# A change to a kernel

A Trainium2 kernel in raw Bass. Each change is traced through the code before it is run; then its result is given, and at the end why.

## The inputs

From the reference program:

~~~python
kernel_name = 'mk_gnn_preln_d1_gnn_r8_93fdd7'
_drawn_inputs = setup_inputs
def setup_inputs(seed: int=0):
    np.random.seed(seed)
    _w = jnp.asarray
    def _rec_inputs():
        import jax
        import jax.numpy as jnp
        _gk = jax.random.key(seed)
        x = -0.000202 + 1 * jax.random.normal(jax.random.fold_in(_gk, 1), (6250, 128), jnp.float32)
        _s = jax.random.randint(jax.random.fold_in(_gk, 2), (100000,), 0, 6250, jnp.int32)
        _d = jax.random.randint(jax.random.fold_in(_gk, 3), (100000,), 0, 6250, jnp.int32)
        _loop = jnp.arange(6250, dtype=jnp.int32)
        src = jnp.concatenate([_s, _d, _loop])
        dst = jnp.concatenate([_d, _s, _loop])
        _o = jnp.argsort(dst, stable=True)
        src = src[_o]
        dst = dst[_o]
        edge_type_3 = jax.random.randint(jax.random.fold_in(_gk, 12), (206250,), 0, 3, jnp.int32)
        node_type_3 = jax.random.randint(jax.random.fold_in(_gk, 13), (6250,), 0, 3, jnp.int32)
        return (x, src, dst, edge_type_3, node_type_3)
    x, src, dst, edge_type_3, node_type_3 = _rec_inputs()
    def _L0_gnn_setup():
        import jax, jax.numpy as jnp
        import numpy as np
        N_NODES = 6250
        N_EDGES = 100000
        D = 128
        T = 3
        NODE_IN = D + T * D
        key = jax.random.key(seed)
        ks = jax.random.split(key, 8)
        scale = 0.05
        return {'node_feature': jax.random.normal(ks[0], (N_NODES, D), jnp.float32), 'W_e': jax.random.normal(ks[1], (T, D, D), jnp.float32) * scale, 'b_e': jnp.zeros((T, D), jnp.float32), 'W_n': jax.random.normal(ks[2], (T, D, NODE_IN), jnp.float32) * scale, 'b_n': jnp.zeros((T, D), jnp.float32), 'edge_src': jax.random.randint(ks[3], (N_EDGES,), 0, N_NODES, jnp.int32), 'edge_dst': jax.random.randint(ks[4], (N_EDGES,), 0, N_NODES, jnp.int32), 'edge_type': jax.random.randint(ks[5], (N_EDGES,), 0, T, jnp.int32), 'node_type': jax.random.randint(ks[6], (N_NODES,), 0, T, jnp.int32)}
    _L0_gnn_all = _L0_gnn_setup()
    _L0_gnn_in = {k: v for k, v in _L0_gnn_all.items() if k in ('W_e', 'b_e', 'W_n', 'b_n')}
    del _L0_gnn_all
    return {'x': x, 'src': src, 'dst': dst, 'edge_type_3': edge_type_3, 'node_type_3': node_type_3, 'L0_gnn_W_e': _L0_gnn_in['W_e'], 'L0_gnn_b_e': _L0_gnn_in['b_e'], 'L0_gnn_W_n': _L0_gnn_in['W_n'], 'L0_gnn_b_n': _L0_gnn_in['b_n']}
def setup_inputs(seed=0):
    import zlib
    import numpy as np
    out = dict(_drawn_inputs(seed))
    spreads = {'L0_gnn_b_e': (0.0, 0.1), 'L0_gnn_b_n': (0.0, 0.1)}
    factors = {}
    for name, (base, spread) in spreads.items():
        noise = np.random.default_rng([zlib.crc32(name.encode()), seed]).standard_normal(out[name].shape)
        drawn = base * np.exp(spread * noise) if base else spread * noise
        out[name] = jnp.asarray(drawn.astype(out[name].dtype))
    for name, factor in factors.items():
        out[name] = (out[name] * factor).astype(out[name].dtype)
    return out
~~~

## The kernel

This version passes the check below. Parts that the changes do not touch are left out, as marked.

~~~python
import concourse.bass as bass
from concourse import mybir
from contextlib import ExitStack
F32 = mybir.dt.float32
I32 = mybir.dt.int32
BF16 = mybir.dt.bfloat16
F16 = mybir.dt.float16
ALU = mybir.AluOpType
ACT = mybir.ActivationFunctionType
AX_X = mybir.AxisListType.X
P = 128
T = 3
EPS = 1e-5
TPG = 4
GE = TPG * P
UN = 4
HN = 8
CHUNKS = (8, 24)
# ... lines 19 to 35 stand in the diff
MC = 7
SLOPE = 15.5
SLACK = 64
AHEAD = 72
def build(nc, x, src, dst, etype, ntype, w_e, b_e, w_n, b_n, out):
    N, D = x.shape
    E = src.shape[0]
    NB = -(-N // P)
    NF = N // P
    NR = N - NF * P
    NR16 = NR // 16 * 16
# ... lines 47 to 67 stand in the diff
    own_hT = nc.dram_tensor("own_hT", [NB, D, P], F32, kind="Internal").ap()
    D0, D1 = 1, NS - 8
    DENSE = [("build", k) for k in range(BG)]
# ... lines 71 to 75 left out
    EARLY = BG
    SIZE = {"build": 2, "prod": 3, "finish": 9}
    def dealt(finishing):
# ... lines 79 to 81 left out
        hand, at, room = {}, EARLY, 0.0
        for s in steps:
# ... lines 84 to 86 left out
                room -= SIZE[DENSE[z][0]]
                z += 1
            hand[s], at = DENSE[at:z], z
# ... lines 90 to 100 stand in the diff
            fin.append(max(ready[i] + 1, fin[-1] + 2 if fin else 0))
        return at, last, ready, order, fin
# ... lines 103 to 109 left out
    ADD_S, ADD_D, THROUGH = [], [], []
    n = 0
    for s in range(STEPS):
        if s < NS:
            n += 1
# ... lines 115 to 121 stand in the diff
        return [q for q in range(NQ) if LAST[q] + 1 == s]
    def turns_of(s):
        return [q for q in range(NQ) if LAST[q] + 1 == s]
# ... lines 125 to 141 left out
    with ExitStack() as ctx:
        def sb(name, shape, dt=F32):
            return ctx.enter_context(nc.sbuf_tensor(name, shape, dt))
        def sem(name):
            return ctx.enter_context(nc.semaphore(name))
        acc = sb("acc", [P, T, NA])
        nodes = acc[:, :, LEFT:LEFT + NB * P]
        flat = acc[:, :, :].rearrange("p t n -> p (t n)")
        mem = sb("mem", [P, NB * 3 * D // 2])
# ... lines 151 to 168 stand in the diff
                  for a in range(2)]
# ... lines 170 to 179 stand in the diff
        mid = sb("mid", [P, GB])
        bound = sb("bound", [P, GB])
        all_ok = sb("all_ok", [P, 1])
# ... lines 183 to 192 stand in the diff
        bias_p = spare[0:3, 3 * TD:5 * TD].rearrange("t (k o) -> t k o", k=2)
        bias_h = spare[0:3, 5 * TD:6 * TD].bitcast(BF16).rearrange("t (k o) -> t k o", k=2)
# ... lines 195 to 219 left out
        made = work[:, MC * D:MC * D + MC * 3 * D // 2].bitcast(BF16).rearrange("p (h v d) -> p h v d", h=MC, v=3)
        hT_own = work[:, 3 * MC * D:3 * MC * D + 4 * D].rearrange("p (s d) -> p s d", s=4)
# ... lines 222 to 228 stand in the diff
        psE = ps[4:6]
        psS = ps[0]
        psI = ps[1]
        psB = ps[2:5]
        psQ = ps[5:7]
        psF = ps[7]
        edges_in = sem("edges_in")
# ... lines 236 to 241 left out
        consts = sem("consts")
# ... lines 243 to 245 left out
        pads = sem("pads")
# ... lines 247 to 258 left out
        turn_t = sem("turn_t")
        turn_a = sem("turn_a")
        turn_d = sem("turn_d")
# ... lines 262 to 264 left out
        acc_zero = sem("acc_zero")
# ... lines 266 to 287 left out
        dhot_ok = sem("dhot_ok")
        d_build = sem("d_build")
        d_count = sem("d_count")
        d_prod = sem("d_prod")
        d_sum = sem("d_sum")
        d_turn = sem("d_turn")
# ... lines 294 to 324 left out
        SETS = "AAAAAADDDADADDA"
        IDX, LOW, KEY, PAIR, OK, TYP = 4, 6, 7, 9, 13, 14
# ... lines 327 to 334 stand in the diff
            return i % 2 == 0 or i < SHARED
        def set_sem(m):
            e = SETS[m]
            return turn_a if e == "A" else turn_d, SETS[:m + 1].count(e)
        block = ctx.enter_context(nc.Block())
        @block.sync
        def _(sp):
            for c in range(3):
                a, b = CUTS[c], min(CUTS[c + 1], NF)
                sp.dma_start(xb[:, a * D:b * D],
                             x[a * P:b * P, :].rearrange("(b p) d -> p b d", p=P)).then_inc(x_in[c], 16)
# ... lines 346 to 365 stand in the diff
                sp.dma_start(own_hT[i, :, :], hT[:, i % HN, :]).then_inc(hT_out[i % HN], 16)
                sp.wait_ge(tab_msg[i % UN], i // UN + 1)
                sp.dma_start(table[i * P:(i + 1) * P, :], msg[:, i % UN, :]).then_inc(tab_out[i % UN], 16)
                for k in range(i, min(i + 1, EDGE_LOADS)):
                    load_edges(k)
            for s in range(HN):
                sp.wait_ge(hT_out[s], 16 * len(range(s, NB, HN)))
            for s in range(UN):
                sp.wait_ge(tab_out[s], ROWS_OUT[s])
            def load_planes(m):
                if m >= 3:
                    sp.wait_ge(m_low, m - 2)
# ... lines 378 to 427 left out
            for a in range(4):
                sp.wait_ge(o_st[a], 16 * len(range(a, NB, 4)))
        @block.gpsimd
        def _(pool):
            pool.iota(iota_p, [[1, P]], base=0, channel_multiplier=0,
                      allow_small_or_imprecise_dtypes=True).then_inc(consts, 1)
# ... lines 434 to 448 stand in the diff
                pool.wait_ge(h_ok, CHUNKS[0] + k + 1)
                a = 5 * EW + k * GE
# ... lines 451 to 459 stand in the diff
            for g in range(NS):
                if g >= SLOTS:
                    pool.wait_ge(grp_mm, g - (SLOTS - 1))
                for u in range(TPG):
# ... lines 464 to 466 left out
                    ).then_inc(landed[g % SLOTS], 16)
            pool.wait_ge(ctl_ok, 1)
            rest = pool.value_load(flag[0:1, 0:1], min_val=0, max_val=1)
            with pool.If(rest > 0):
                pool.wait_ge(d_prod, NQ * MC)
                pool.wait_ge(grp_mm, NS)
                pool.wait_ge(d_build, 2 * NQ * BG)
                pool.iota(fb_iw, [[1, TD]], base=1, channel_multiplier=0,
                          allow_small_or_imprecise_dtypes=True).then_inc(fb_iota, 1)
                turns = pool.alloc_register("turns")
                pool.reg_mov(turns, 1)
                with pool.Fori(0, G) as r:
                    pool.wait_ge(fb_go, pool.snap(turns, min_val=1))
# ... lines 480 to 486 left out
        def _(pe):
            n = [0]
            def weight(a):
                if n[0] >= 2:
# ... lines 491 to 499 stand in the diff
                weight(we_raw[:, t, :])
            def tr(i):
                pe.wait_ge(h_ok, i + 1)
                pe.transpose(psT[i % 2][:, 0:P], h[:, i % UN, :], ident[:, :]).then_inc(h_t, 1)
# ... lines 504 to 516 left out
            def turn(m, n, cols):
                if m >= 2:
# ... lines 519 to 524 stand in the diff
                for b in range(n):
                    t = pe.matmul(psE[m % 2][0:1, b * P:(b + 1) * P], col(b), ident[:, :], start=True, stop=True)
                t.then_inc(turn_t, 1)
            def part(u):
                return slice(u * P, (u + 1) * P)
            pe.wait_ge(w_c, n[0])
            tr(0)
            for i in range(NB):
# ... lines 533 to 535 left out
                if i in TURN_AT:
# ... lines 537 to 545 left out
                    elif m < KEY:
                        pe.wait_ge(low_ok, 1)
                        row(m, GB, lambda b: lo[:, b:b + 1])
# ... lines 549 to 560 stand in the diff
            turn(TYP, 1, lambda t: nt_f)
            for k in range(UN):
                pe.wait_ge(tab_msg[k], len(range(k, NB, UN)))
            pe.wait_ge(*set_sem(OK))
            pe.wait_ge(*set_sem(TYP))
            def gathered(s):
                pe.wait_ge(landed[s % SLOTS], 16 * TPG * (s // SLOTS + 1))
                pe.wait_ge(hot_ok, s + 1)
                if s >= 1:
                    pe.wait_ge(acc_add, ADD_S[s - 1])
                to = psS[:, 0:T * WG].rearrange("p (t w) -> p t w", t=T)
                for u in range(TPG):
                    m = pe.matmul(to[:, :, OFF[u]:OFF[u] + WS], rows[:, s % SLOTS, u, :],
# ... lines 574 to 591 stand in the diff
                if c == 0:
                    pe.wait_ge(d_count, 2 * BG * (q + 1))
                    if q >= 2:
                        pe.wait_ge(acc_add, ADD_D[q - 2])
                if q == 0:
                    pe.wait_ge(m_low, c + 1)
# ... lines 598 to 611 stand in the diff
                if j >= 1:
                    pe.wait_ge(fin_ok, j)
# ... lines 614 to 663 left out
        def _(act):
# ... lines 665 to 683 left out
            def copy_t(i):
# ... lines 685 to 688 left out
                act.copy(hT[:, i % HN, :], psT[i % 2][:, 0:P]).then_inc(hT_ok, 1)
# ... lines 690 to 694 left out
            def take(m):
                act.wait_ge(turn_t, m + 1)
# ... lines 697 to 706 stand in the diff
            for t in range(T):
                weight(weT[:, t * D:(t + 1) * D], P)
            act.wait_ge(norm_ok, 1)
            norm(0)
            for i in range(NB):
                if i + 1 < NB:
                    if i + 1 in DEVIATE:
                        deviations(DEVIATE.index(i + 1) + 1)
                    if i + 1 in CHUNKS:
                        act.wait_ge(norm_ok, CHUNKS.index(i + 1) + 2)
# ... lines 717 to 723 left out
            act.wait_ge(turn_t, TYP + 1)
            act.copy(ntT[:, :], psE[TYP % 2][:, 0:NB]).then_inc(turn_a, 1)
            def counted(i):
# ... lines 727 to 737 stand in the diff
            def plane_mid(m):
                act.wait_ge(m_rest, m + 1)
                act.copy(planes[:, m * MC:(m + 1) * MC, 1, :], st[m % 3][:, :, :]).then_inc(m_mid, 1)
            def kept_top(k):
# ... lines 742 to 746 left out
                act.copy(made[:, :, 0, :], raw[:, :, :]).then_inc(k_top, 1)
# ... lines 748 to 810 left out
        def _(dve):
            c = [0]
            def link(ins):
                c[0] += 1
                ins.then_inc(dv, 1)
                dve.wait_ge(dv, c[0])
# ... lines 817 to 828 left out
            def three_rows(b, to):
                part, top = bias_p, bias_h
# ... lines 831 to 869 left out
            half = (CUTS[2] + CUTS[3]) // 2
            chunk_stats(CUTS[2], half, False)
# ... lines 872 to 923 stand in the diff
            iota_n = psI[:, 0:P]
            iota_b = iota_n[:, 0:T * WS].unsqueeze(1).to_broadcast(shape)
            def hot(s):
                if s >= 4:
                    dve.wait_ge(grp_mm, s - 3)
                dve.tensor_tensor(onehot[:, s % 4, :, :], iota_b, key[:, s, :].unsqueeze(2).to_broadcast(shape),
                                  ALU.is_equal).then_inc(hot_ok, 1)
# ... lines 931 to 945 stand in the diff
            def take_low():
# ... lines 947 to 965 stand in the diff
            take_low()
            take_key(0)
            relu(SHARED + 6)
            take_key(1)
            dve.wait_ge(turn_a, 1)
            own = wnT[:, 0, :].rearrange("p (t o) -> p t o", t=T)
# ... lines 972 to 977 left out
            dve.wait_ge(turn_a, SETS[:PAIR + 1].count("A"))
            dve.wait_ge(turn_d, SETS[:PAIR + 2].count("D"))
# ... lines 980 to 985 stand in the diff
            link(dve.tensor_reduce(rest_row[:, :], psE[OK % 2][0:1, 0:P], AX_X, ALU.min))
# ... lines 987 to 995 stand in the diff
                dve.tensor_tensor(there, sums_, there, ALU.add).then_inc(acc_add, 1)
            def add(s):
# ... lines 998 to 1016 stand in the diff
                dve.tensor_tensor(st[m % 3][:, :, :], st[m % 3][:, :, :], planes[:, m * MC:(m + 1) * MC, 0, :],
                                  ALU.subtract).then_inc(m_rest, 1)
            def plane_low(m):
                dve.wait_ge(m_mid, m + 1)
                dve.tensor_tensor(planes[:, m * MC:(m + 1) * MC, 2, :], st[m % 3][:, :, :],
                                  planes[:, m * MC:(m + 1) * MC, 1, :], ALU.subtract).then_inc(m_low, 1)
            def kept_rest(k):
                dve.wait_ge(k_top, k + 1)
                dve.tensor_tensor(raw[:, :, :], raw[:, :, :], made[:, :, 0, :], ALU.subtract).then_inc(k_rest, 1)
            def kept_low(k):
                dve.wait_ge(k_mid, k + 1)
                dve.tensor_tensor(made[:, :, 2, :], raw[:, :, :], made[:, :, 1, :], ALU.subtract).then_inc(k_low, 1)
            def finish(j):
# ... lines 1030 to 1032 left out
                for t in range(T):
                    if t:
                        dve.wait_ge(fin_part, (T - 1) * j + t)
                    dve.scalar_tensor_tensor(out=xr[:, j % 4, :], in0=psF[:, t * D:(t + 1) * D], scalar=mask[:, t, i:i + 1],
                                             in1=xr[:, j % 4, :], op0=ALU.mult, op1=ALU.add).then_inc(
                                                 fin_part if t < T - 1 else fin_ok, 1)
            assert (NB - 2) % 2 == 1 and T * WS <= P
            dve.wait_ge(hT_ok, NB - 1)
# ... lines 1041 to 1047 stand in the diff
            plane_rest(1)
            plane_low(0)
# ... lines 1050 to 1052 left out
            plane_low(2)
            dve.wait_ge(turn_a, SETS.count("A"))
            for t in range(T):
                m = dve.tensor_scalar(mask[:, t, :], ntT[:, :], float(t), None, ALU.is_equal)
            link(m)
            dve.wait_ge(acc_zero, ZEROES + 5 * EW // GE)
            for s in range(STEPS):
                if s + 1 < NS:
                    hot(s + 1)
                coming = [i for kind, i in pieces(s + 1) if kind == "build"]
                for i in coming[:1]:
                    dense_hot(i)
# ... lines 1065 to 1148 left out
~~~

## The check

Each version is built for the chip and then run in the instruction-level simulator with its race detector on. The run must end, and the outputs must be finite and agree with the reference within bounds. A version can fail by a data race, a semaphore race, a deadlock, NaN or inf, wrong values, a read of memory that it has not written, or a refusal by the build. The simulator fills memory that was never written with NaN and refuses most reads of bytes that still belong to an earlier tile.

## Change 1, to the kernel above

~~~diff
--- before.py
+++ after.py
@@ -19,17 +19,27 @@
 DEVIATE = (7, 18)
 FAR = 1 << 20
 PAD_TYPE = -8000000
-BATCHES = 25
-BG = 6
+BATCHES = 23
+BW = 3
+BG = 2 * BW
+WT = 9
+WE = WT * P
 SLOTS = 6
 OFF = (0, 3, 9, 11)
 WID = (8, 8, 7, 9)
 WS = 9
 MID = 9
-LEFT = 12
 WG = 20
-HB = 50
-HH = HB // 2
+D_OFF = (0, 4, 8, 12, 18, 21, 25, 28, 31)
+D_WID = (9, 8, 8, 7, 6, 8, 8, 9, 9)
+D_WS = 9
+D_MID = 18
+MT = 4
+SL = 40
+PC = 10
+OWN = ((0, 1, 2, 3), (5, 6, 7, 8))
+LEFT = 20
+HB = 49
 HOTS = 3
 WIDE = 8
 WAKE = 10
@@ -47,21 +57,26 @@
     G = -(-E // GE)
     GF = E // GE
     ER = E - GF * GE
-    GB = -(-G // P)
     TD = T * D
-    ND = BATCHES * BG
-    NS = G - ND
-    GD = NS
+    NW = BATCHES * BW
+    GD = -(-(E - NW * WE) // GE)
+    NS = GD
+    E0 = GD * GE
+    WF = (E - E0) // WE
+    WR = E - E0 - WF * WE
     NQ = T * BATCHES
-    NA = LEFT + NB * P + WG
+    NA = LEFT + NB * P + SL
     NP = D // P + T
-    EW = GB * GE
     SB_ = 2
-    FIRST = (0, P, GD, GD + P)
-    COUNT = (P, GD - P, P, ND - P)
-    assert D == P and NR and ER and GF == G - 1 and GB == 4 and NB == MC * 7 and NB < HB
-    assert 5 * EW <= T * NA and SLOTS >= GB and OFF[-1] + WS == WG and BG * WG <= 128 and T * HB * WS < 2048
-    assert SLOPE * G * 1.0 <= N and P < GD <= 2 * P and P < ND <= 2 * P
+    GB = SB_ + 1
+    ES = SB_ * GE
+    EW = ES + WE
+    JT = HB * D_WS
+    COUNT = (P, GD - P)
+    assert D == P and NR and ER and GF == G - 1 and NB == MC * 7 and NB == HB
+    assert WF == NW - 1 and WR and NW <= P and BW * SL <= 128 and HB * PC <= 512 and max(D_WID) == D_WS
+    assert 5 * EW <= T * NA and EW % 4 == 0 and OFF[-1] + WS == WG and D_OFF[-1] + D_WS == SL and T * JT < 2048
+    assert LEFT >= D_MID and SLOPE * G * 1.0 <= N and P < GD <= 2 * P
     table = nc.dram_tensor("message_table", [NB * P, TD], F32, kind="Internal").ap()
     table_rows = table.rearrange("n (t d) -> (n t) d", t=T)
     kept_planes = nc.dram_tensor("kept_planes", [(T - 1) * MC, P, MC * 3 * D], BF16, kind="Internal").ap()
@@ -90,11 +105,15 @@
         return hand
     def touches(g, i):
         return SLOPE * g - SLACK - MID <= (i + 1) * P - 1 and SLOPE * g + AHEAD + WG > i * P
+    def wide_touches(w, i):
+        first = SLOPE * (GD + w * WE / GE)
+        return first - SLACK - D_MID <= (i + 1) * P - 1 and first + AHEAD + SL > i * P
     def plan(hand):
         at = {i: s for s in range(D0, D1 + 1) for kind, i in hand[s] if kind == "prod"}
         last = [at[q * MC + MC - 1] for q in range(NQ)]
-        done = list(range(GD)) + [last[NQ - BATCHES + k // BG] + 2 for k in range(ND)]
-        ready = [max(done[g] for g in range(G) if touches(g, i)) for i in range(NB)]
+        wide_done = [last[NQ - BATCHES + w // BW] + 2 for w in range(NW)]
+        ready = [max([g for g in range(GD) if touches(g, i)] + [wide_done[w] for w in range(NW) if wide_touches(w, i)])
+                 for i in range(NB)]
         order = sorted(range(NB), key=lambda i: (ready[i], i))
         fin = []
         for i in order:
@@ -115,7 +134,7 @@
             ADD_S.append(n)
         for q in range(NQ):
             if LAST[q] + 2 == s:
-                n += BG
+                n += BW
                 ADD_D.append(n)
         THROUGH.append(n)
     def sums_of(s):
@@ -151,18 +170,21 @@
         planes = mem[:, :].bitcast(BF16).rearrange("p (h v d) -> p h v d", h=NB, v=3)
         rows = sb("rows", [P, SLOTS, TPG, D])
         def prep(a, k):
-            return a[:, k * EW:(k + 1) * EW].rearrange("p (b j) -> p b j", b=GB)
+            return a[:, k * EW:(k + 1) * EW]
+        def near(a):
+            return a[:, 0:ES].rearrange("p (b j) -> p b j", b=SB_)
+        def far(a):
+            return a[:, ES:EW]
         e_src, e_dst, e_typ = (prep(flat, k).bitcast(I32) for k in range(3))
         e_rel, e_ok = (prep(flat, k) for k in (3, 4))
         e_idx = rows[:, 0:SB_, :, :].rearrange("p s u d -> p s (u d)")
         e_key = prep(mem, 0)
-        e_jlo = mem[:, EW:2 * EW].rearrange("p (a b j) -> p a b j", a=2, b=2)
-        e_hi = mem[:, 2 * EW:2 * EW + 2 * GE].rearrange("p (b j) -> p b j", b=2).bitcast(I32)
-        e_th = mem[:, 2 * EW + 2 * GE:3 * EW].rearrange("p (b j) -> p b j", b=2)
-        spare = mem[:, 3 * EW:]
-        AB = HB * BG * WG
-        JW = HB * sum(WID)
-        JAT = [HB * sum(WID[:u]) for u in range(TPG)]
+        e_jlo = mem[:, EW:EW + 2 * WE].rearrange("p (a j) -> p a j", a=2)
+        e_hi = mem[:, EW + 2 * WE:EW + 3 * WE].bitcast(I32)
+        spare = mem[:, EW + 3 * WE:]
+        AB = HB * BW * SL
+        JW = HB * max(sum(D_WID[u] for u in own) for own in OWN)
+        JAT = {u: HB * sum(D_WID[v] for v in own if v < u) for own in OWN for u in own}
         JB = max(AB, NB * D)
         arena = sb("arena", [P, JB + HOTS * JW // 2])
         counts = [arena[:, a * AB // 2:(a + 1) * AB // 2].bitcast(F16).rearrange("p (h c) -> p h c", h=HB)
@@ -170,10 +192,12 @@
         jhot = arena[:, JB:JB + HOTS * JW // 2].bitcast(BF16).rearrange("p (a j) -> p a j", a=HOTS)
         xb = arena[:, 0:NB * D]
         wn_raw = arena[:, NB * D:NB * D + T * NP * D].rearrange("p (t i) -> p t i", t=T)
-        lhot = sb("lhot", [P, HOTS, TPG, P], BF16)
+        lhot = sb("lhot", [P, HOTS, len(OWN[0]), P], BF16)
+        jmid = sb("jmid", [P, 2, HB * D_WID[MT]], BF16)
+        lmid = sb("lmid", [P, 2, P], BF16)
         onehot = sb("onehot", [P, 4, TPG, T * WS])
         iota_c = sb("iota_c", [P, 1])
-        iota_j = {w: sb(f"iota_j{w}", [P, HB * w], F16) for w in sorted(set(WID))}
+        iota_j = sb("iota_j", [P, HB * D_WS], F16)
         iota_l = sb("iota_l", [P, P], F16)
         ident = sb("ident", [P, P])
         lo = sb("lo", [P, GB])
@@ -183,10 +207,10 @@
         rest_row = sb("rest_row", [1, 1])
         idx = sb("idx", [P, NS, TPG], I32)
         key = sb("key", [P, GD, TPG], F16)
-        jkey = sb("jkey", [P, ND, TPG])
-        lkey = sb("lkey", [P, ND, TPG])
+        jkey = sb("jkey", [P, NW, WT])
+        lkey = sb("lkey", [P, NW, WT])
         col_s = sb("col_s", [1, -(-GD // 4) * 4], I32)
-        col_d = sb("col_d", [1, BATCHES, 8], I32)
+        col_d = sb("col_d", [1, BATCHES, 4], I32)
         flag = sb("flag", [1, 4], I32)
         we_raw = spare[:, 0:TD].rearrange("p (t i) -> p t i", t=T)
         bias = [spare[0:3, (1 + k) * TD:(2 + k) * TD] for k in range(2)]
@@ -222,7 +246,7 @@
         fb_h_own = work[:, 0:D]
         fb_hT_own = work[:, D:2 * D]
         xr = sb("xr", [P, 4, D])
-        slots = sb("slots", [BG * WG, 2, D])
+        slots = sb("slots", [BW * SL, 2, D])
         ps = [ctx.enter_context(nc.psum_tensor(f"ps{i}", [P, 512], F32)) for i in range(8)]
         psT = ps[0:2]
         psH = [ps[2], ps[3], ps[6], ps[7]]
@@ -327,8 +351,9 @@
         TURN_AT = (22, 24, 26, 28, 30, 32, 34, 36, 41, 42, 44, 45, 46)
         SHARED = 35
         ZEROES = -(-(T * NA - 5 * EW) // GE)
-        EDGE_LOADS = 3 * (GB + 1) + 1
+        EDGE_LOADS = 3 * (GB + 1)
         CUTS = (0,) + CHUNKS + (NB,)
+        PAIRS = (range(0, MT + 1), range(MT + 1, WT))
         def blk(i):
             return slice(i * D, (i + 1) * D)
         def act_has(i):
@@ -346,20 +371,18 @@
             sp.wait_ge(xpad, 1)
             sp.dma_start(xb[0:NR16, NF * D:NB * D], x[NF * P:NF * P + NR16, :]).then_inc(x_in[2], 16)
             sp.dma_start(xb[NR16:NR, NF * D:NB * D], x[NF * P + NR16:N, :]).then_inc(x_in[2], 16)
-            tail = COUNT[GB - 1] - 1
             def load_edges(k):
                 a, b = k // (GB + 1), k % (GB + 1)
-                to, e0 = ((e_dst, dst), (e_src, src), (e_typ, etype), (e_dst, dst))[a]
-                if a == T:
-                    sp.dma_start(to[tail:tail + 1, GB - 1, ER:GE],
-                                 e0[E - (GE - ER):E].rearrange("(r j) -> r j", r=1)).then_inc(edges_in, 16)
-                elif b == GB:
-                    sp.dma_start(to[tail:tail + 1, GB - 1, 0:ER],
-                                 e0[GF * GE:E].rearrange("(r j) -> r j", r=1)).then_inc(edges_in, 16)
+                to, e0 = ((e_dst, dst), (e_src, src), (e_typ, etype))[a]
+                if b < SB_:
+                    sp.dma_start(near(to)[0:COUNT[b], b, :], e0[b * P * GE:(b * P + COUNT[b]) * GE]
+                                 .rearrange("(r j) -> r j", j=GE)).then_inc(edges_in, 16)
+                elif b == SB_:
+                    sp.dma_start(far(to)[0:WF, :], e0[E0:E0 + WF * WE]
+                                 .rearrange("(r j) -> r j", j=WE)).then_inc(edges_in, 16)
                 else:
-                    n = COUNT[b] if b < GB - 1 else tail
-                    sp.dma_start(to[0:n, b, :], e0[FIRST[b] * GE:(FIRST[b] + n) * GE]
-                                 .rearrange("(r j) -> r j", j=GE)).then_inc(edges_in, 16)
+                    sp.dma_start(far(to)[WF:NW, 0:WR], e0[E0 + WF * WE:E]
+                                 .rearrange("(r j) -> r j", r=1)).then_inc(edges_in, 16)
             sp.wait_ge(pads, 3)
             for i in range(NB):
                 sp.wait_ge(hT_ok, i + 1)
@@ -434,15 +457,15 @@
             pool.iota(iota_c[:, :], [[0, 1]], base=0, channel_multiplier=1,
                       allow_small_or_imprecise_dtypes=True).then_inc(consts, 1)
             pool.memset(xb[:, NF * D:NB * D], 0.0).then_inc(xpad, 1)
-            pool.memset(e_src[:, 1:GB:2, :], 0).then_inc(pads, 1)
-            pool.memset(e_typ[:, 1:GB:2, :], PAD_TYPE).then_inc(pads, 1)
-            pool.memset(e_dst[:, 1:GB:2, :], FAR).then_inc(pads, 1)
-            for b in (0, 2):
-                pool.iota(bound[:, b:b + 2], [[P, 2]], base=FIRST[b], channel_multiplier=1,
-                          allow_small_or_imprecise_dtypes=True).then_inc(consts, 1)
-            for w in iota_j:
-                pool.iota(iota_j[w][:, :], [[1, HB * w]], base=1, channel_multiplier=0,
-                          allow_small_or_imprecise_dtypes=True).then_inc(consts, 1)
+            pool.memset(e_src[:, GE:EW], 0).then_inc(pads, 1)
+            pool.memset(e_typ[:, GE:EW], PAD_TYPE).then_inc(pads, 1)
+            pool.memset(e_dst[:, GE:EW], FAR).then_inc(pads, 1)
+            pool.iota(bound[:, 0:SB_], [[4 * P, SB_]], base=0, channel_multiplier=4,
+                      allow_small_or_imprecise_dtypes=True).then_inc(consts, 1)
+            pool.iota(bound[:, SB_:GB], [[0, 1]], base=4 * GD, channel_multiplier=WT,
+                      allow_small_or_imprecise_dtypes=True).then_inc(consts, 1)
+            pool.iota(iota_j[:, :], [[1, HB * D_WS]], base=1, channel_multiplier=0,
+                      allow_small_or_imprecise_dtypes=True).then_inc(consts, 1)
             pool.iota(iota_l[:, :], [[1, P]], base=1, channel_multiplier=0,
                       allow_small_or_imprecise_dtypes=True).then_inc(consts, 1)
             for k in range(ZEROES):
@@ -451,9 +474,9 @@
                 pool.memset(flat[:, a:min(a + GE, T * NA)], 0.0).then_inc(acc_zero, 1)
             for done, array in enumerate((1, 0, 3, 2, 4)):
                 pool.wait_ge(edge_done, done + 1)
-                for k in range(EW // GE):
-                    a = array * EW + k * GE
-                    pool.memset(flat[:, a:a + GE], 0.0).then_inc(acc_zero, 1)
+                for k in range(4):
+                    a = array * EW + k * EW // 4
+                    pool.memset(flat[:, a:a + EW // 4], 0.0).then_inc(acc_zero, 1)
             pool.wait_ge(turn_a, IDX + SB_)
             for s in range(UN):
                 pool.wait_ge(tab_out[s], ROWS_OUT[s])
@@ -491,9 +514,9 @@
                     pe.wait_ge(w_c, n[0] - 1)
                 pe.transpose(psT[n[0] % 2][:, 0:P], a, ident[:, :]).then_inc(w_t, 1)
                 n[0] += 1
-            pe.wait_ge(consts, 8)
+            pe.wait_ge(consts, 6)
             for k in range(WAKE):
-                pe.matmul(psE[k % 2][:, 0:HB * WIDE], iota_l[:, :], iota_j[WIDE][:, :], start=True, stop=True)
+                pe.matmul(psE[k % 2][:, 0:HB * WIDE], iota_l[:, :], iota_j[:, 0:HB * WIDE], start=True, stop=True)
             pe.wait_ge(ident_ok, 1)
             pe.wait_ge(we_in, 16)
             for t in range(T):
@@ -519,6 +542,12 @@
                     pe.wait_ge(*set_sem(m - 2))
                 for u in range(n):
                     t = pe.transpose(psE[m % 2][:, u * P:(u + 1) * P], cols(u), ident[:, :])
+                t.then_inc(turn_t, 1)
+            def turn_wide(m, a, tiles):
+                pe.wait_ge(*set_sem(m - 2))
+                for n, u in enumerate(tiles):
+                    t = pe.transpose(psE[m % 2][:, n * NW:(n + 1) * NW], e_jlo[0:NW, a, u * P:(u + 1) * P],
+                                     ident[0:NW, 0:NW])
                 t.then_inc(turn_t, 1)
             def row(m, n, col):
                 pe.wait_ge(*set_sem(m - 2))
@@ -549,12 +578,12 @@
                     elif m < PAIR:
                         if m == KEY:
                             pe.wait_ge(key_ok, 1)
-                        turn(m, TPG, lambda u: e_key[:, m - KEY, part(u)])
+                        turn(m, TPG, lambda u: near(e_key)[:, m - KEY, part(u)])
                     else:
                         if m == PAIR:
                             pe.wait_ge(jkey_ok, 1)
                         b, a = divmod(m - PAIR, 2)
-                        turn(m, TPG, lambda u: e_jlo[:, a, b, part(u)])
+                        turn_wide(m, a, PAIRS[b])
             pe.wait_ge(ok_all, 1)
             row(OK, 1, lambda b: all_ok[:, 0:1])
             pe.wait_ge(types_ok, 1)
@@ -574,18 +603,25 @@
                                   onehot[:, s % 4, u, :].rearrange("p (t w) -> p t w", t=T),
                                   start=(u == 0), stop=(u == TPG - 1), skip_group_check=True)
                 m.then_inc(grp_mm, 1)
+            def hots(i, u):
+                if u == MT:
+                    return lmid[:, i // 2 % 2, :], jmid[:, i // 2 % 2, :]
+                return lhot[:, i % HOTS, OWN[i % 2].index(u), :], jhot[:, i % HOTS, JAT[u]:JAT[u] + HB * D_WID[u]]
             def count(i):
                 pe.wait_ge(dhot_ok, i + 1)
-                for half in range(2):
-                    m = 2 * i + half
+                for part in range(2):
+                    m = 2 * i + part
                     if m >= 3:
                         pe.wait_ge(d_count, m - 2)
-                    to = psB[m % 3][:, 0:HH * WG].rearrange("p (h w) -> p h w", w=WG)
-                    for u in range(TPG):
-                        a = JAT[u] + half * HH * WID[u]
-                        t = pe.matmul(to[:, :, OFF[u]:OFF[u] + WID[u]], lhot[:, i % HOTS, u, 0:P],
-                                      jhot[:, i % HOTS, a:a + HH * WID[u]],
-                                      start=(u == 0), stop=(u == TPG - 1), skip_group_check=True)
+                    low = (2 * (i % 2) + part) * PC
+                    tiles = [u for u in range(WT) if D_OFF[u] < low + PC and D_OFF[u] + D_WID[u] > low]
+                    to = psB[m % 3][:, 0:HB * PC].rearrange("p (h w) -> p w h", w=PC)
+                    for u in tiles:
+                        a, z = max(D_OFF[u], low), min(D_OFF[u] + D_WID[u], low + PC)
+                        rows_hot, cols_hot = hots(i, u)
+                        t = pe.matmul(to[:, a - low:z - low, :], rows_hot,
+                                      cols_hot[:, HB * (a - D_OFF[u]):HB * (z - D_OFF[u])],
+                                      start=(u == tiles[0]), stop=(u == tiles[-1]), skip_group_check=True)
                     t.then_inc(d_build, 1)
             def product(i):
                 q, c = divmod(i, MC)
@@ -598,14 +634,14 @@
                 elif q % BATCHES == 0:
                     pe.wait_ge(plane_in[c], 16 * (q // BATCHES))
                 for e in range(MC):
-                    m = pe.matmul(psQ[q % 2][0:BG * WG, 0:3 * D], counts[q % 2][:, c * MC + e, :],
+                    m = pe.matmul(psQ[q % 2][0:BW * SL, 0:3 * D], counts[q % 2][:, c * MC + e, :],
                                   planes[:, c * MC + e, :, :].rearrange("p v d -> p (v d)"), start=(c + e == 0),
                                   stop=(c == MC - 1 and e == MC - 1))
                 m.then_inc(d_prod, 1)
             def turn_slots(q):
                 pe.wait_ge(d_sum, q + 1)
-                pe.transpose(psQ[q % 2][:, 3 * D:3 * D + BG * WG], slots[:, q % 2, :],
-                             ident[0:BG * WG, 0:BG * WG]).then_inc(d_turn, 1)
+                pe.transpose(psQ[q % 2][:, 3 * D:3 * D + BW * SL], slots[:, q % 2, :],
+                             ident[0:BW * SL, 0:BW * SL]).then_inc(d_turn, 1)
             def finish(j):
                 i = ORDER[j]
                 pe.wait_ge(hT_ld[j % 4], 16 * (j // 4 + 1))
@@ -697,10 +733,14 @@
                 if m < IDX:
                     act.copy(wnT[:, m, :], psE[m % 2][:, 0:TD]).then_inc(turn_a, 1)
                     return
-                b, to = (m - IDX, idx) if m < LOW else ((m - PAIR) // 2, jkey)
-                n = COUNT[b] if m < LOW else COUNT[SB_ + b]
-                act.copy(to[:, b * P:b * P + n, :].rearrange("p g u -> p u g"),
-                         psE[m % 2][:, :].rearrange("p (u g) -> p u g", u=TPG)[:, :, 0:n]).then_inc(turn_a, 1)
+                if m < LOW:
+                    b = m - IDX
+                    act.copy(idx[:, b * P:b * P + COUNT[b], :].rearrange("p g u -> p u g"),
+                             psE[m % 2][:, :].rearrange("p (u g) -> p u g", u=TPG)[:, :, 0:COUNT[b]]).then_inc(turn_a, 1)
+                    return
+                tiles = PAIRS[(m - PAIR) // 2]
+                act.copy(jkey[:, :, tiles[0]:tiles[-1] + 1].rearrange("p g u -> p u g"),
+                         psE[m % 2][:, 0:len(tiles) * NW].rearrange("p (u g) -> p u g", g=NW)).then_inc(turn_a, 1)
             act.wait_ge(zeroed, 2)
             act.activation(warm[:, :], eps[:, 0:1], ACT.Sqrt, bias=zero[:, 0:1])
             deviations(0)
@@ -727,11 +767,12 @@
                 q, k = divmod(i, BG)
                 if k == 0 and q >= 2:
                     act.wait_ge(d_prod, (q - 1) * MC)
-                for half in range(2):
-                    m = 2 * i + half
+                for part in range(2):
+                    m = 2 * i + part
+                    a = (2 * k + part) * PC
                     act.wait_ge(d_build, m + 1)
-                    act.copy(counts[q % 2][:, half * HH:(half + 1) * HH, k * WG:(k + 1) * WG],
-                             psB[m % 3][:, 0:HH * WG].rearrange("p (h w) -> p h w", w=WG)).then_inc(d_count, 1)
+                    act.copy(counts[q % 2][:, :, a:a + PC],
+                             psB[m % 3][:, 0:HB * PC].rearrange("p (h w) -> p h w", w=PC)).then_inc(d_count, 1)
             def plane_top(m):
                 act.wait_ge(m_in[m % 3], 16 * (m // 3 + 1))
                 act.copy(planes[:, m * MC:(m + 1) * MC, 0, :], st[m % 3][:, :, :]).then_inc(m_top, 1)
@@ -872,52 +913,62 @@
             inverses(1)
             chunk_stats(half, CUTS[3])
             def parts(a, u):
-                return a[:, :, u * P:(u + 1) * P]
-            sp_b = slice(0, SB_)
-            de_b = slice(SB_, GB)
+                return near(a)[:, :, u * P:(u + 1) * P]
+            def tile(a, u):
+                return far(a)[:, u * P:(u + 1) * P]
+            def level(a):
+                return a[:, 0:SB_].unsqueeze(2)
             dve.wait_ge(edges_in, 16 * EDGE_LOADS)
-            dve.wait_ge(consts, 8)
-            dve.scalar_tensor_tensor(out=e_idx, in0=e_src[:, sp_b, :], scalar=float(T), in1=e_typ[:, sp_b, :],
+            dve.wait_ge(consts, 6)
+            dve.scalar_tensor_tensor(out=e_idx, in0=near(e_src), scalar=float(T), in1=near(e_typ),
                                      op0=ALU.mult, op1=ALU.add).then_inc(idx_ok, 1)
-            link(dve.tensor_reduce(mid[:, :], parts(e_dst, 2), AX_X, ALU.min))
-            link(dve.tensor_reduce(lo[:, :], e_dst, AX_X, ALU.min))
+            dve.tensor_reduce(mid[:, 0:SB_], parts(e_dst, 2), AX_X, ALU.min)
+            dve.tensor_reduce(mid[:, SB_:GB], tile(e_dst, MT), AX_X, ALU.min)
+            dve.tensor_reduce(lo[:, 0:SB_], near(e_dst), AX_X, ALU.min)
+            link(dve.tensor_reduce(lo[:, SB_:GB], far(e_dst), AX_X, ALU.min))
             inverses(2)
-            link(dve.scalar_tensor_tensor(out=lo[:, :], in0=mid[:, :], scalar=float(MID), in1=lo[:, :],
+            dve.scalar_tensor_tensor(out=lo[:, 0:SB_], in0=mid[:, 0:SB_], scalar=float(MID), in1=lo[:, 0:SB_],
+                                     op0=ALU.subtract, op1=ALU.min)
+            link(dve.scalar_tensor_tensor(out=lo[:, SB_:GB], in0=mid[:, SB_:GB], scalar=float(D_MID), in1=lo[:, SB_:GB],
                                           op0=ALU.subtract, op1=ALU.min))
             dve.sem_inc(low_ok, 1)
-            link(dve.tensor_scalar(bound[:, :], bound[:, :], SLOPE, float(SLACK), ALU.mult, ALU.subtract))
+            link(dve.tensor_scalar(bound[:, :], bound[:, :], SLOPE / 4, float(SLACK), ALU.mult, ALU.subtract))
             link(dve.tensor_tensor(mid[:, :], lo[:, :], bound[:, :], ALU.subtract))
             link(dve.tensor_scalar(mid[:, :], mid[:, :], float(SLACK + AHEAD), float(FAR), ALU.is_gt, ALU.mult))
             link(dve.tensor_tensor(bound[:, :], bound[:, :], mid[:, :], ALU.add))
             for u in range(TPG):
                 dve.scalar_tensor_tensor(out=parts(e_rel, u), in0=parts(e_dst, u), scalar=float(OFF[u]),
-                                         in1=lo[:, :].unsqueeze(2).to_broadcast([P, GB, P]),
+                                         in1=level(lo).to_broadcast([P, SB_, P]),
                                          op0=ALU.subtract, op1=ALU.subtract)
-            link(dve.tensor_tensor(e_key, e_dst, bound[:, :].unsqueeze(2).to_broadcast([P, GB, GE]), ALU.is_ge))
+            for u in range(WT):
+                dve.scalar_tensor_tensor(out=tile(e_rel, u), in0=tile(e_dst, u), scalar=float(D_OFF[u]),
+                                         in1=lo[:, SB_:GB].to_broadcast([P, P]), op0=ALU.subtract, op1=ALU.subtract)
+            dve.tensor_tensor(near(e_key), near(e_dst), level(bound).to_broadcast([P, SB_, GE]), ALU.is_ge)
+            link(dve.tensor_tensor(far(e_key), far(e_dst), bound[:, SB_:GB].to_broadcast([P, WE]), ALU.is_ge))
             dve.sem_inc(edge_done, 1)
             link(dve.scalar_tensor_tensor(out=e_ok, in0=e_rel, scalar=0.0, in1=e_key, op0=ALU.is_ge, op1=ALU.mult))
             for u in range(TPG):
-                m = dve.scalar_tensor_tensor(out=parts(e_ok, u), in0=parts(e_rel, u), scalar=float(WID[u]),
-                                             in1=parts(e_ok, u), op0=ALU.is_lt, op1=ALU.mult)
+                dve.scalar_tensor_tensor(out=parts(e_ok, u), in0=parts(e_rel, u), scalar=float(WID[u]),
+                                         in1=parts(e_ok, u), op0=ALU.is_lt, op1=ALU.mult)
+            for u in range(WT):
+                m = dve.scalar_tensor_tensor(out=tile(e_ok, u), in0=tile(e_rel, u), scalar=float(D_WID[u]),
+                                             in1=tile(e_ok, u), op0=ALU.is_lt, op1=ALU.mult)
             link(m)
-            link(dve.scalar_tensor_tensor(out=e_key[:, sp_b, :], in0=e_typ[:, sp_b, :], scalar=float(WS),
-                                          in1=e_rel[:, sp_b, :], op0=ALU.mult, op1=ALU.add))
-            dve.scalar_tensor_tensor(out=e_key[:, sp_b, :], in0=e_key[:, sp_b, :], scalar=1.0, in1=e_ok[:, sp_b, :],
+            link(dve.scalar_tensor_tensor(out=near(e_key), in0=near(e_typ), scalar=float(WS),
+                                          in1=near(e_rel), op0=ALU.mult, op1=ALU.add))
+            dve.scalar_tensor_tensor(out=near(e_key), in0=near(e_key), scalar=1.0, in1=near(e_ok),
                                      op0=ALU.add, op1=ALU.mult).then_inc(key_ok, 1)
-            link(dve.tensor_scalar(e_hi, e_src[:, de_b, :], 7, None, ALU.arith_shift_right))
-            link(dve.scalar_tensor_tensor(out=e_jlo[:, 1, :, :], in0=e_hi, scalar=-float(P), in1=e_src[:, de_b, :],
+            link(dve.tensor_scalar(e_hi, far(e_src), 7, None, ALU.arith_shift_right))
+            dve.scalar_tensor_tensor(out=e_jlo[:, 1, :], in0=e_hi, scalar=-float(P), in1=far(e_src),
+                                     op0=ALU.mult, op1=ALU.add)
+            link(dve.scalar_tensor_tensor(out=e_jlo[:, 0, :], in0=far(e_typ), scalar=float(JT), in1=e_hi,
                                           op0=ALU.mult, op1=ALU.add))
             dve.sem_inc(edge_done, 1)
-            link(dve.scalar_tensor_tensor(out=e_th, in0=e_typ[:, de_b, :], scalar=float(HB), in1=e_hi,
+            link(dve.scalar_tensor_tensor(out=e_jlo[:, 0, :], in0=far(e_rel), scalar=float(HB), in1=e_jlo[:, 0, :],
                                           op0=ALU.mult, op1=ALU.add))
-            for u in range(TPG):
-                m = dve.scalar_tensor_tensor(out=e_jlo[:, 0, :, u * P:(u + 1) * P], in0=parts(e_th, u),
-                                             scalar=float(WID[u]), in1=parts(e_rel[:, de_b, :], u),
-                                             op0=ALU.mult, op1=ALU.add)
-            link(m)
             dve.sem_inc(edge_done, 1)
-            link(dve.scalar_tensor_tensor(out=e_jlo[:, 0, :, :], in0=e_jlo[:, 0, :, :], scalar=1.0,
-                                          in1=e_ok[:, de_b, :], op0=ALU.add, op1=ALU.mult))
+            link(dve.scalar_tensor_tensor(out=e_jlo[:, 0, :], in0=e_jlo[:, 0, :], scalar=1.0,
+                                          in1=far(e_ok), op0=ALU.add, op1=ALU.mult))
             dve.sem_inc(jkey_ok, 1)
             three_rows(1, bn_3[:, :])
             shape = [P, TPG, T * WS]
@@ -931,15 +982,24 @@
             def dense_hot(i):
                 q, k = divmod(i, BG)
                 t, b = divmod(q, BATCHES)
-                g = b * BG + k
+                w, side = b * BW + k // 2, k % 2
                 if i >= HOTS:
                     dve.wait_ge(d_build, 2 * (i - HOTS + 1))
-                for u in range(TPG):
-                    w = WID[u]
-                    dve.tensor_scalar(jhot[:, i % HOTS, JAT[u]:JAT[u] + HB * w], iota_j[w][:, :],
-                                      float(t * HB * w), jkey[:, g, u:u + 1], ALU.add, ALU.is_equal)
-                dve.tensor_tensor(lhot[:, i % HOTS, :, :], (iota_l[:, :] if i < 2 else iota_n).unsqueeze(1).to_broadcast([P, TPG, P]),
-                                  lkey[:, g, :].unsqueeze(2).to_broadcast([P, TPG, P]), ALU.is_equal).then_inc(dhot_ok, 1)
+                def column_hot(to, u):
+                    dve.tensor_scalar(to, iota_j[:, 0:HB * D_WID[u]], float(t * JT), jkey[:, w, u:u + 1],
+                                      ALU.add, ALU.is_equal)
+                numbers = iota_l[:, :] if i < 2 else iota_n
+                for u in OWN[side]:
+                    column_hot(jhot[:, i % HOTS, JAT[u]:JAT[u] + HB * D_WID[u]], u)
+                if side == 0:
+                    column_hot(jmid[:, i // 2 % 2, :], MT)
+                    dve.tensor_tensor(lmid[:, i // 2 % 2, :], numbers, lkey[:, w, MT:MT + 1].to_broadcast([P, P]),
+                                      ALU.is_equal)
+                u = OWN[side][0]
+                full = [P, len(OWN[side]), P]
+                dve.tensor_tensor(lhot[:, i % HOTS, :, :], numbers.unsqueeze(1).to_broadcast(full),
+                                  lkey[:, w, u:u + len(OWN[side])].unsqueeze(2).to_broadcast(full),
+                                  ALU.is_equal).then_inc(dhot_ok, 1)
             def taken(m, to, n):
                 dve.wait_ge(turn_t, m + 1)
                 return to.rearrange("p g u -> p u g"), psE[m % 2][:, :].rearrange("p (u g) -> p u g", u=TPG)[:, :, 0:n]
@@ -947,19 +1007,21 @@
                 dve.wait_ge(turn_t, LOW + 1)
                 got = psE[LOW % 2]
                 dve.tensor_scalar(col_s[:, 0:GD], got[0:1, 0:GD], float(LEFT), None, ALU.add)
-                dve.tensor_scalar(col_d[:, :, 0:BG], got[0:1, 2 * P:2 * P + ND].rearrange("p (b k) -> p b k", k=BG),
+                dve.tensor_scalar(col_d[:, :, 0:BW], got[0:1, SB_ * P:SB_ * P + NW].rearrange("p (b k) -> p b k", k=BW),
                                   float(LEFT), None, ALU.add).then_inc(turn_d, 1)
             def take_key(b):
-                dve.tensor_copy(*taken(KEY + b, key[:, FIRST[b]:FIRST[b] + COUNT[b], :], COUNT[b])).then_inc(turn_d, 1)
+                dve.tensor_copy(*taken(KEY + b, key[:, b * P:b * P + COUNT[b], :], COUNT[b])).then_inc(turn_d, 1)
             def take_low_bits(b):
-                n = COUNT[SB_ + b]
-                to, at = taken(PAIR + 2 * b + 1, lkey[:, b * P:b * P + n, :], n)
-                dve.tensor_scalar(to, at, 1.0, None, ALU.add).then_inc(turn_d, 1)
+                m, tiles = PAIR + 2 * b + 1, PAIRS[b]
+                dve.wait_ge(turn_t, m + 1)
+                dve.tensor_scalar(lkey[:, :, tiles[0]:tiles[-1] + 1].rearrange("p g u -> p u g"),
+                                  psE[m % 2][:, 0:len(tiles) * NW].rearrange("p (u g) -> p u g", g=NW),
+                                  1.0, None, ALU.add).then_inc(turn_d, 1)
             relu(SHARED)
             link(dve.scalar_tensor_tensor(out=e_ok, in0=e_typ, scalar=0.0, in1=e_ok, op0=ALU.is_lt, op1=ALU.max))
             dve.sem_inc(edge_done, 1)
             relu(SHARED + 2)
-            link(dve.tensor_reduce(all_ok[:, :], e_ok.rearrange("p b j -> p (b j)"), AX_X, ALU.min))
+            link(dve.tensor_reduce(all_ok[:, :], e_ok, AX_X, ALU.min))
             dve.sem_inc(ok_all, 1)
             dve.sem_inc(edge_done, 1)
             relu(SHARED + 4)
@@ -980,6 +1042,8 @@
             dense_hot(0)
             relu(SHARED + 12)
             take_low_bits(1)
+            dve.wait_ge(turn_a, SETS[:PAIR + 3].count("A"))
+            dve.wait_ge(turn_d, SETS[:PAIR + 4].count("D"))
             dense_hot(1)
             assert SHARED + 12 == NB - 2
             dve.wait_ge(turn_t, OK + 1)
@@ -987,9 +1051,9 @@
             dve.tensor_scalar(flag[:, 0:1], rest_row[:, :], -1.0, 1.0, ALU.mult, ALU.add).then_inc(ctl_ok, 1)
             dve.sem_inc(turn_d, 1)
             cols = [dve.alloc_register(f"col{k}") for k in range(4)]
-            dense_cols = [dve.alloc_register(f"dense_col{k}") for k in range(8)]
-            def at_col(reg):
-                return bass.ds(dve.snap(reg, min_val=0, max_val=NA - WG), WG)
+            dense_cols = [dve.alloc_register(f"dense_col{k}") for k in range(4)]
+            def at_col(reg, width):
+                return bass.ds(dve.snap(reg, min_val=0, max_val=NA - width), width)
             def add_to(there, sums_, count):
                 if count > 1:
                     dve.wait_ge(acc_add, count - 1)
@@ -998,19 +1062,19 @@
                 if s % 4 == 0:
                     dve.load(cols, col_s[0:1, s:s + 4])
                 dve.wait_ge(grp_mm, s + 1)
-                add_to(acc[:, :, at_col(cols[s % 4])], psS[:, 0:T * WG].rearrange("p (t w) -> p t w", t=T), ADD_S[s])
+                add_to(acc[:, :, at_col(cols[s % 4], WG)], psS[:, 0:T * WG].rearrange("p (t w) -> p t w", t=T), ADD_S[s])
             def dense_add(q):
                 t, b = divmod(q, BATCHES)
                 dve.load(dense_cols, col_d[0:1, b, :])
                 dve.wait_ge(d_turn, q + 1)
-                for k in range(BG):
-                    add_to(acc[:, t, at_col(dense_cols[k])], psQ[q % 2][:, 3 * D + k * WG:3 * D + (k + 1) * WG],
-                           ADD_D[q] - BG + k + 1)
+                for k in range(BW):
+                    add_to(acc[:, t, at_col(dense_cols[k], SL)], psQ[q % 2][:, 3 * D + k * SL:3 * D + (k + 1) * SL],
+                           ADD_D[q] - BW + k + 1)
             def dense_sum(q):
                 dve.wait_ge(d_prod, (q + 1) * MC)
                 if q >= 2:
                     dve.wait_ge(d_turn, q - 1)
-                dve.tensor_reduce(slots[:, q % 2, :], psQ[q % 2][0:BG * WG, 0:3 * D].rearrange("p (v d) -> p d v", v=3),
+                dve.tensor_reduce(slots[:, q % 2, :], psQ[q % 2][0:BW * SL, 0:3 * D].rearrange("p (v d) -> p d v", v=3),
                                   AX_X, ALU.add).then_inc(d_sum, 1)
             def plane_rest(m):
                 dve.wait_ge(m_top, m + 1)
@@ -1041,7 +1105,6 @@
             link(dve.tensor_copy(iota_n, iota_l[:, :]))
             dense_hot(2)
             hot(0)
-            dve.wait_ge(turn_a, SETS[:PAIR + 3].count("A"))
             dense_hot(3)
             plane_rest(0)
             dense_hot(4)
~~~

### Trace

1. Hunks in order.
   - Constants: BATCHES 23, BW, BG 6, WT, WE, D_OFF, D_WID, MT, SL, PC, OWN, LEFT 20, HB 49.
   - Sizes: NW, GD, E0, WF, WR, NA, ES, EW, JT, COUNT and the asserts.
   - Plan: `wide_touches`, `wide_done`. ADD_D steps by BW.
   - Buffers: `near`/`far` views of acc; `e_key`, `e_jlo`, `e_hi` and `spare` in mem; arena, JAT, `jmid`, `lmid`, one `iota_j`, `jkey`, `lkey`, `col_d`, `slots`.
   - Loads: EDGE_LOADS, PAIRS, `load_edges` (edges_in).
   - Pool: pads memsets, `bound` and `iota_j` iotas (consts), the clearing of `flat` (acc_zero).
   - PE: consts wait, `turn_wide` (psE), `hots`/`count` (psB), product and turn_slots (psQ).
   - ACT: `take`, `counted`.
   - DVE: edge preparation, `dense_hot`, `take_low`, `take_low_bits`, register widths, and a turn_a wait moved earlier.

2. Sizes. E=206250, N=6250, NB=49. NW=23*3=69, WE=1152, NW*WE=79488. GD=ceil(126762/512)=248, E0=126976. E-E0=79274, so WF=68 and WR=938. NS=248, NQ=69. ES=1024, EW=1024+1152=2176. NA=20+6272+40=6332. JT=441. The asserts: WF==NW-1 holds, BW*SL=120, HB*PC=490, T*JT=1323, 5*EW=10880 <= 18996, SLOPE*G=6246.5 <= 6250. All hold.

3. Edge loads. k=0..11 gives a=k//4, b=k%4. b=0 and b=1 load 128 and 120 full rows, b=2 loads 68 rows of 1152, and b=3 loads row 68 with 205312..206250, which is 938 values. Does any unloaded byte get read? `pool.memset(e_src[:, GE:EW], 0)` and its two siblings cover near block 1 and the far part, and near block 0 is loaded on all 128 rows. `sp.wait_ge(pads, 3)` orders the memsets before the loads. The DVE wait is 16*12, which matches 12 loads. Closed.

4. Consts. Increments: iota_p, iota_c, two for `bound`, one `iota_j`, one `iota_l`, in total 6. The waits printed ask 6. The bounds step is 4 per narrow group and WT=9 per wide one, scaled by SLOPE/4. 1152/512*4 is 9, so the scale fits.

5. Wide keys. `e_jlo[:, 0, :]` becomes typ*441+hi, then adds rel*49, then (+1)*ok. The column hot compares iota+t*441 with it, and its index is rel*49+hi. In `count` the output is viewed as "p (h w) -> p w h", so w runs outside and h inside, which matches the slice `HB*(a-D_OFF[u])`. Values reach 1323, and the fp16 iota itself only 441, so both are exact.

6. Do the parts cover all 40 columns? low=0: tiles 0,1,2 cover 0..9. low=10: tiles 1..4 cover 10..19. low=20: tiles 4..7 cover 20..29. low=30: tiles 6,7,8 cover 30..39. Side 0 uses own tiles 0..3 plus `jmid`; side 1 uses 5..8 plus `jmid`. The first tile has start and clears the bank's bits; later tiles add where set and overwrite where clear, as the Trainium skill's PSUM page states. Every column read by ACT is written.

7. `jmid` reuse. dense_hot(i), i even, writes slot i//2%2, last read by counts i-4 and i-3. The wait `d_build >= 2*(i-2)` covers count i-3. TensorE completes matmuls in order. Closed. `jhot` holds 3*1666 bf16 = 2499 words, and the arena reserves that much. The counts take 2*2940=5880 words of JB=6272.

8. Transposes. `turn_wide` reads rows 0:69, writes 5*69=345 or 4*69=276 columns of one bank, with a 69x69 identity. jkey tiles 0..4 exist before dense_hot(0). dense_hot(1) needs tiles 5..8, and the two waits added before it supply `SETS[:PAIR + 3]` and `SETS[:PAIR + 4]`. ACT and PE need nothing from DVE after dense_hot(0) for turn 11, as far as printed. Closed.

9. Registers. `dve.load(dense_cols, col_d[0:1, b, :])` loads four where three are written by `take_low`. The fourth register is never used in `range(BW)`. Whether a left-out line initialises it is not shown. Column values lie in 2..6269, and the snap limit is 6332-40=6292.

10. Clearing acc. First part: ZEROES=-(-(18996-10880)//512), 8116/512=15.85, so 16 increments of `acc_zero`. Second part: five arrays, each now `for k in range(4)` with chunks of EW//4=544, so 20 increments. 4*544=2176 covers each array fully. Total 36.
    What does DVE wait for? The untouched line is `dve.wait_ge(acc_zero, ZEROES + 5 * EW // GE)`. Python evaluates (5*2176)//512 = 10880//512 = 21, since 21*512=10752. The wait is 16+21=37.
    Check with the constants before the change: EW=4*512=2048, NA=12+6272+20=6304, ZEROES=ceil((18912-10240)/512)=17, loop 5*4=20, total 37. The wait is 17+20=37, so it agreed exactly.
    After the change 36 increments meet a wait for 37. Can another increment help? The printed Pool code has only these two loops on `acc_zero`. The left-out lines are unchanged, and an extra one there would have let the old wait pass before the clearing ended.

11. Consequence. DVE stops before the `for s in range(STEPS)` loop. It issues no `hot(1)` and no adds. PE needs `hot_ok >= 2` for group 1 and `acc_add`. Pool stalls on grp_mm once the six slots are full. Nothing raises acc_zero any more.

12. Space. acc grows 336 B, arena 396 B, jmid and lmid 1688 B, jkey plus lkey 168 B; iota_j shrinks 1518 B, col_d 432 B, and idx and key 120 B together. The net is about 0.5 KiB. The total cannot be formed from the printed lines. Broadcasts such as `lo[:, SB_:GB].to_broadcast([P, P])` and the strided PSUM output show no illegal engine or memory.

13. Ranking. The missing increment (36 against 37) holds on every schedule and precedes the main loop. The possible doubts, the fourth column register and the unseen space total, are weaker. The forecast is a hang of DVE at the acc_zero wait, with the other engines stuck behind it.

Verdict before the run: it deadlocks (chance of passing: 3 in 100).

### Result

The version deadlocked.

~~~text
DeadlockException: Deadlock detected!
simulate(): machine quiescent with 25 timeline(s) still parked — deadlock:
  core 0 I-14791: parked on SemWait { wait: SyncWait { sync_type: semaphore, id: 158, ant_name: Some("m_rest"), wait_mode: sem_ge_imm, wait_value: Some(4), wait_reg: None }, receive_overhead_ns: 8 }
  core 0 I-17042: parked on SemWait { wait: SyncWait { sync_type: semaphore, id: 132, ant_name: Some("acc_zero"), wait_mode: sem_ge_imm, wait_value: Some(37), wait_reg: None }, receive_overhead_ns: 7 }
[cut]
~~~

## Trying a fix

Step 10 found this fault. The message parks I-17042 on `acc_zero` for 37, against 36 increments; the `m_rest` wait for 4 follows from it. The message is cut there. The DVE wait must count four clears per array; no other printed `acc_zero` wait has the slip.

~~~diff
--- before.py
+++ after.py
@@ -1119,5 +1119,5 @@
                 m = dve.tensor_scalar(mask[:, t, :], ntT[:, :], float(t), None, ALU.is_equal)
             link(m)
-            dve.wait_ge(acc_zero, ZEROES + 5 * EW // GE)
+            dve.wait_ge(acc_zero, ZEROES + 5 * 4)
             for s in range(STEPS):
                 if s + 1 < NS:
~~~

The wait becomes 16 + 20 = 36, exactly what the two Pool loops give, so DVE enters its main loop only after all of `flat` is cleared. No memory or instruction is added. The risk lies in what the deadlock hid: the wide counts, the register-addressed adds of width 40 and the finish plan. Their printed waits and ranges agree, so a pass is likelier than a second fault. Chance of passing: 84 in 100.

The patched version passed the check.

The run confirms that the wait for 36 is met and that no second fault stops this check; the patched version was not run on a chip. The patch cures the fault: all 36 clears still precede the first add, and it gives up no part of the change. That the `m_rest` park "follows from it" rests on left-out lines. The count 4 now stands by hand in both `range(4)` and the wait, so one shared constant would be safer.

## Why change 1 failed

The rule comes from the code: a `wait_ge` passes only if the increments of its semaphore add up to at least the value that it asks for.

Before the change, `range(EW // GE)` and the wait's `5 * EW // GE` used the same quotient, and `EW` was a whole multiple of `GE`. Both therefore gave the same count. The change kept only the wait's half of that pair.

A chip would hang too, since no printed code raises `acc_zero` a 37th time; the Trainium skill's page on debugging hangs lists an unsatisfiable semaphore wait among the causes.

The trace in hindsight. The forecast was right. Step 10 decided it, and step 11 drew the stall of DVE before the main loop. The absence of further increments of `acc_zero` in steps 10 and 11 rested partly on left-out lines, as did step 8's claim about PE and ACT; in the simulator the deadlock shows that `acc_zero` never reached 37 and the pass shows that it reaches 36, and the pass also bears out the claim of step 8. The patched version keeps the fourth register load of step 9 and the sizes of step 12, so for the simulator and the build both doubts are closed.

To carry over. When a change gives a loop that increments a semaphore a new trip count, recompute every wait on that semaphore with the new sizes, including waits the diff leaves untouched; a formula such as `5 * EW // GE` is sure to match only while `EW` is a multiple of `GE` and the loop runs `EW // GE` times.
